# A change to a kernel

A Trainium2 kernel in raw Bass. Each change is traced through the code before it is run; then its result is given, and at the end why.

## The inputs

The reference program's inputs, by name, type and shape:

~~~text
x: float32 [3125, 256]
src: int32 [53125]
dst: int32 [53125]
edge_weight: float32 [53125]
L0_gnn_W: float32 [256, 256]
L0_gnn_bias: float32 [256]
L0_ffn_W_gat: float32 [256, 16]
L0_ffn_att_src: float32 [4, 4]
L0_ffn_att_dst: float32 [4, 4]
L0_ffn_b_gat: float32 [16]
L0_ffn_ln_gamma: float32 [16]
L0_ffn_ln_beta: float32 [16]
L0_ffn_W1: float32 [4, 256, 512]
L0_ffn_b1: float32 [4, 512]
L0_ffn_W2: float32 [4, 512, 256]
L0_ffn_b2: float32 [4, 256]
L0_ffn_edge_index: int32 [2, 32768]
~~~

## The kernel

This version passes the check below. Parts that the changes do not touch are left out, as marked.

~~~python
import concourse.bass as bass
from concourse import mybir
from contextlib import ExitStack
P = 128
class Steps:
    def __init__(self, engine, sem):
        self.engine, self.sem, self.value, self.offset = engine, sem, 0, 0
    def mark(self, instruction):
        self.value += 1
        instruction.then_inc(self.sem, 1)
    def wait(self):
        self.engine.wait_ge(self.sem, self.value + self.offset)
    def done(self, instruction):
        self.mark(instruction)
        self.wait()
    def enter(self, index, per_turn):
        self.begun, self.per_turn, self.offset = self.value, per_turn, index * per_turn
    def leave(self, turns):
        assert self.value == self.begun + self.per_turn, self.value - self.begun
        self.value, self.offset = self.begun + turns * self.per_turn, 0
def gnn_moe_kernel(nc, x, src, dst, edge_weight, W, bias, W_gat, att_src, att_dst, b_gat,
                   ln_gamma, ln_beta, W1, b1, W2, b2, edge_index, out):
    F32, I32, F16, BF16 = mybir.dt.float32, mybir.dt.int32, mybir.dt.float16, mybir.dt.bfloat16
    ALU, ACT, AX = mybir.AluOpType, mybir.ActivationFunctionType, mybir.AxisListType.X
    ds = bass.ds
    N, D = x.shape
    KD = D // P
    NT = -(-N // P)
    N_LAST = N - (NT - 1) * P
    NP_ = NT * P
    E1 = src.shape[0]
    HALF = 13
    G = 2 * HALF
    NG = -(-E1 // (P * G))
    C1 = NG * G
    E1_LAST = E1 - (P - 1) * C1
    U = 8
    K1 = -(-((P * C1 + (P - 1) * NT) // P) // U) * U
    L = -(-(P * G + 2 * (P - 1) * NT) // P // 2) * 2
    EX, _, HID = W1.shape
# ... lines 41 to 43 left out
    ROW = CH + 2 * HEADS
    E2 = edge_index.shape[1]
    C2E = E2 // P
    C2 = NT + C2E
    U2 = 12
    T2 = -(-C2 // U2)
    C2T = T2 * U2
    CG = -(-C2T // NG)
    SUB = 4
    SUBS = U2 // SUB
    LOOPS = -(-NT // U2)
    COUNT_TURNS = 3
    RANK_0 = COUNT_TURNS
    PLACE_TURN = RANK_0 + T2
    MOVE_0 = PLACE_TURN + 1
    MARK_0 = MOVE_0 + T2
    SLOTS = 6
# ... lines 61 to 67 stand in the diff
    MIDDLE = float(NP_ // 2)
    NO_CHUNK = 4096.0
    BLK = 512
    TB = BLK // P
    NBLK = NT // TB
    assert NT == NBLK * TB + 1 and NP_ // 2 <= 2048
    ctx = ExitStack()
    with ctx:
        def sb(name, shape, dt=F32):
            return ctx.enter_context(nc.sbuf_tensor(name, shape, dt))
        def sem(name):
            return ctx.enter_context(nc.semaphore(name))
# ... lines 80 to 85 stand in the diff
        big_w = sb("big_w", [P, 2 * EX * KD * HID])
        big_h = sb("big_h", [P, 2 * KH * BLK])
        big_g = sb("big_g", [P, max(C2G * ROW, (C2T + 1) * NT)])
        big_y = sb("big_y", [P, 2 * TB * D])
        REGION = max(4 * K1 + 9 * C1, (4 * HEADS + 3) * C2)
        region = sb("region", [P, REGION])
        def part(place, start, shape, dt=F32):
            n = 1
            for s in shape:
                n *= s
            words = n if dt in (F32, I32) else -(-n // 2)
            assert start + words <= place.shape[1], (place.shape, start, shape)
            v = place[:, start:start + words]
            if dt is not F32:
                v = v.bitcast(dt)
            if len(shape) == 2:
                v = v.rearrange("p (a b) -> p a b", b=shape[1])
            elif len(shape) == 3:
                v = v.rearrange("p (a b c) -> p a b c", b=shape[1], c=shape[2])
            return v, start + words
        xT, _ = part(big_t, 0, [KD, NP_])
# ... lines 107 to 116 stand in the diff
        V20, _ = part(big_t, 0, [NS, C2])
        W1_sb, n_ = part(big_w, 0, [KD, EX, HID])
# ... lines 119 to 125 stand in the diff
        GT, _ = part(big_g, 0, [C2G, ROW])
        ochunk, n_ = part(big_g, 0, [2, HALF, L])
        pay_oh, n_ = part(big_g, n_, [2, HALF, 2 * L])
        PT, _ = part(big_g, 0, [C2T + 1, NT])
# ... lines 130 to 135 stand in the diff
        pack_i, n_ = part(region, n_, [K1], I32)
        n_sorting = n_
        lane1, n_ = part(region, n_, [C1])
        chunk1, n_ = part(region, n_, [C1])
        payload, n_ = part(region, n_, [2, C1])
        n_ranked = n_
        src1, n_ = part(region, n_, [C1], I32)
        dst1, n_ = part(region, n_, [C1], I32)
        tile1, n_ = part(region, n_, [C1])
# ... lines 145 to 151 stand in the diff
        lane2, n_ = part(region, n_, [C2T + LOOPS * U2])
        col2, n_ = part(region, n_, [C2T + LOOPS * U2])
        tmp2, n_ = part(region, n_, [C2T])
        tmp2i, n_ = part(region, n_, [C2T], I32)
        ad_e, n_ = part(region, 0, [HEADS, C2])
        e_e, n_ = part(region, n_, [HEADS, C2])
        f_e, n_ = part(region, n_, [HEADS, C2])
        s_e, n_ = part(region, n_, [HEADS, C2])
# ... lines 160 to 166 stand in the diff
        iota_k = sb("iota_k", [P, K1])
        iota_p = sb("iota_p", [P, 1])
        first_g, _ = part(big_h, 0, [NT, NG])
        bias_b = sb("bias_b", [P, D])
        w_sb = sb("w_sb", [P, KD, D])
# ... lines 172 to 175 left out
        b2_sb = sb("b2_sb", [EX, D])
# ... lines 177 to 179 left out
        eps_c = sb("eps_c", [P, 1])
        xn = sb("xn", [P, T5, D])
        xnT = sb("xnT", [P, T5, KD, P])
        bucket = sb("bucket", [P, 6, NT])
# ... lines 184 to 195 stand in the diff
        msgs, n_ = part(big_m, 0, [U, D])
        S1, _ = part(big_m, n_, [U, P])
        cnt = [part(big_m, i * NT * NG, [NT, NG])[0] for i in range(6)]
        cnt_i, _ = part(big_m, 6 * NT * NG, [NT, NG], I32)
        by_g = [part(big_y, i * NT * NG, [NG, NT])[0] for i in range(3)]
# ... lines 201 to 210 left out
        key_tile, _ = part(starts, 0, [C2], I32)
        node_sums, n_ = part(big_m, 0, [NT, NS])
        agg, n_ = part(big_m, n_, [NT, CH])
        agg2, n_gT = part(big_m, n_, [NT, CH])
        sc4 = sb("sc4", [P, EX, NT])
        gate = sb("gate", [P, EX, NT])
        rank4 = sb("rank4", [P, EX, NT])
        pair = sb("pair", [P, 6, NT])
# ... lines 219 to 227 stand in the diff
            var_b std_b xn_ready_b xn_T_b xnT_copied_b proj_mm_b proj_taken_b xT_done
# ... lines 229 to 235 stand in the diff
            cols_ready cols_T across_ready across_T exp_in exp_out
            sums_ready sums_sent var_c std_c wexp_in wexp_out
            gate_ready gate_T gate_T_copied gb_mm gb_used y_used out_ready out_sent""".split()
        S = {n: sem(n) for n in names}
        h_sent = [sem(f"h_sent{u}") for u in range(T5)]
# ... lines 241 to 246 stand in the diff
        @block.sync
        def _(sp):
            sp.wait_ge(S["pads_set"], 1)
            for place, array, landed in ((src1, src, "ld_src"), (dst1, dst, "ld_dst"),
                                         (payload[:, 0, :], edge_weight, "ld_wt")):
                sp.dma_start(place[0:P - 1, :], array[0:(P - 1) * C1].rearrange("(p c) -> p c", c=C1)).then_inc(S[landed], 16)
                sp.dma_start(place[P - 1:P, 0:E1_LAST], array[(P - 1) * C1:E1].rearrange("(p c) -> p c", p=1)).then_inc(S[landed], 16)
            sp.dma_start(xs[:, 0:NT - 1, :], x[0:(NT - 1) * P, :].rearrange("(t p) d -> p t d", p=P)).then_inc(S["ld_x"], 16)
            sp.dma_start(xs[0:N_LAST, NT - 1, :], x[(NT - 1) * P:N, :]).then_inc(S["ld_x"], 16)
            sp.dma_start(w_sb[:, :, :], W.rearrange("(k p) n -> p k n", p=P)).then_inc(S["ld_w"], 16)
            sp.dma_start(wgat_sb[:, :, :], W_gat.rearrange("(k p) n -> p k n", p=P)).then_inc(S["ld_w"], 16)
            sp.dma_start(bias_b[:, :], bias.unsqueeze(0).to_broadcast([P, D])).then_inc(S["ld_w"], 16)
            for i, v in enumerate((att_src, att_dst)):
                sp.dma_start(att_b[:, i, :], v.rearrange("h e -> (h e)").unsqueeze(0).to_broadcast([P, CH])).then_inc(S["ld_w"], 16)
            for i, v in enumerate((ln_gamma, ln_beta, b_gat)):
                sp.dma_start(gam_b[:, i, :], v.unsqueeze(0).to_broadcast([P, CH])).then_inc(S["ld_w"], 16)
            with nc.allow_non_contiguous_dma(reason="2048 bias words, once"):
                for e in range(EX):
                    sp.dma_start(b1_sb[:, e, :], b1[e, :].rearrange("(j p) -> p j", p=P)).then_inc(S["ld_w"], 16)
            sp.dma_start(b2_sb[:, :], b2).then_inc(S["ld_w"], 16)
            sp.dma_start(key2[:, NT:C2], edge_index[1, :].rearrange("(p c) -> p c", c=C2E)).then_inc(S["ld_keys"], 16)
            sp.dma_start(src2[:, NT:C2], edge_index[0, :].rearrange("(p c) -> p c", c=C2E)).then_inc(S["ld_keys"], 16)
            with sp.Fori(0, NT // T5) as i:
# ... lines 270 to 275 stand in the diff
                sp.dma_start(W2_sb[:, e, :, :], W2[e, :, :].rearrange("(k p) n -> p k n", p=P)).then_inc(S["ld_ffw"], 16)
            sp.wait_ge(S["table_ready"], 1)
            sp.dma_start(gat_dram.rearrange("(t p) r -> p t r", p=P), GT[:, 0:NT, :]).then_inc(S["table_sent"], 16)
            def store_y(tile0, tiles, e, nth):
                sp.wait_ge(S["y_ready"], nth)
                sp.dma_start(y_dram[ds(tile0 * P, tiles * P), e, :].rearrange("(t p) d -> p t d", p=P),
                             y_sb[:, e % 2, 0:tiles, :]).then_inc(y_stored[e % 2], 16)
            with sp.Fori(0, NBLK) as i:
# ... lines 284 to 287 left out
            sp.wait_ge(S["sums_ready"], 1)
            sp.dma_start(sums_dram.rearrange("(p c) s -> p (c s)", p=P), VS.rearrange("p c s -> p (c s)")).then_inc(S["sums_sent"], 16)
            for s in range(2):
                sp.wait_ge(y_stored[s], 16 * (EX // 2) * (NBLK + 1))
            sp.wait_ge(S["down_mm"], 2 * TB + EX * (NBLK * TB + 1))
            for t in range(NT):
                if t >= 3:
                    sp.wait_ge(S["y_used"], t - 2)
                sp.dma_start(y_in[:, t % 3, :, :], y_dram[t * P:(t + 1) * P, :, :]).then_inc(y_loaded[t % 3], 16)
                if t >= 3:
                    sp.wait_ge(S["out_ready"], t - 2)
                    sp.dma_start(out[(t - 3) * P:(t - 2) * P, :], xs[:, t - 3, :]).then_inc(S["out_sent"], 16)
            for t in range(NT - 3, NT):
                sp.wait_ge(S["out_ready"], t + 1)
                rows = P if t < NT - 1 else N_LAST
                sp.dma_start(out[t * P:t * P + rows, :], xs[0:rows, t, :]).then_inc(S["out_sent"], 16)
            sp.wait_ge(S["out_sent"], 16 * NT)
        @block.gpsimd
        def _(pool):
# ... lines 307 to 312 left out
            steps.mark(pool.memset(ident[:, :], 0.0))
            steps.mark(pool.memset(ones[:, :], 1.0))
            steps.mark(pool.memset(tri[:, :], 1.0))
# ... lines 316 to 318 left out
            for v, pattern, cm in ((iota16[:, :], [[1, 512]], 0), (iota_k[:, :], [[1, K1]], 0), (iota_p[:, :], [[0, 1]], 1)):
                steps.mark(pool.iota(v, pattern=pattern, base=0, channel_multiplier=cm, allow_small_or_imprecise_dtypes=True))
            steps.wait()
            steps.mark(pool.memset(first_g[:, :, 0:1], 0.0))
            steps.mark(pool.affine_select(out=ident[:, :], in_=ident[:, :], compare_op=ALU.not_equal, fill=1.0, base=0,
                                          pattern=[[-1, P]], channel_multiplier=1))
            steps.mark(pool.affine_select(out=tri[:, :], in_=tri[:, :], compare_op=ALU.is_gt, fill=0.0, base=0,
                                          pattern=[[1, P]], channel_multiplier=-1))
# ... lines 327 to 333 stand in the diff
            steps.mark(pool.memset(lo2, -1.0))
            steps.mark(pool.memset(hi2, -1.0))
# ... lines 336 to 344 stand in the diff
            for t in range(NT):
                steps.mark(pool.tensor_scalar(OH[:, :, t], hi2, float(t), None, ALU.is_equal))
            steps.wait()
            pool.nop().then_inc(S["tile_hots_ready"], 1)
            with pool.Fori(0, NG) as g:
                pool.wait_ge(S["hots_used"], g * 2 + 1)
                steps.enter(g, 1)
                steps.done(pool.tensor_copy(lane_now[:, :], lane1[:, ds(g * G, HALF)]))
                steps.leave(NG)
                pool.nop(nofuse=True)
                for c in range(HALF):
                    last = pool.tensor_scalar(olane1[:, 0, c, :], iota_k[:, 0:P], lane_now[:, c:c + 1], None, ALU.is_equal)
                last.then_inc(S["lane_hots_ready"], 1)
            pool.wait_ge(S["edges_ready"], 1)
            for u in range(T5):
                pool.wait_ge(h_sent[u], 16 * (NT // T5))
            def gather_turn(turn, side, slots, rows, numbers, table, free, copied, landed):
                pool.tensor_copy(idx_turn[:, side, 0:slots], numbers[:, ds(turn * slots, slots)]).then_inc(copied, 1)
                pool.wait_ge(copied, turn + 1)
                for u in range(slots):
                    pool.wait_ge(free, turn * slots + (u + 1))
                    pool.nop(nofuse=True)
                    pool.indirect_dma_start(rows[:, u, :], None, table,
                                            bass.IndirectOffsetOnAxis(ap=idx_turn[:, side, u:u + 1], axis=0)).then_inc(landed[u], 16)
# ... lines 369 to 375 left out
            pool.wait_ge(S["slots_free"], U + K1)
# ... lines 377 to 383 left out
        def ln_act(act, which):
            out_rows = (lambda i, u: h_out[:, u, :]) if which == "a" else (lambda i, u: GT[:, ds(i * T5 + u, 1), 0:CH])
            def copy(i, u):
# ... lines 387 to 389 left out
                nc.scalar.activation(xnT[:, u, :, :], view, ACT.Copy).then_inc(S[f"xnT_copied_{which}"], 1)
            def copy_whole(i, u):
                act.wait_ge(S[f"xnT_copied_{which}"], T5 + i * T5 + (u + 1))
                nc.scalar.activation(xT[:, :, ds((i * T5 + u) * P, P)], xnT[:, u, :, :], ACT.Copy).then_inc(S["xT_done"], 1)
            def take(i, u, first):
                act.wait_ge(S[f"proj_mm_{which}"], T5 + i * T5 + (u + 1))
                if which == "a" and not first:
                    act.wait_ge(h_sent[u], i * 16)
                width = D if which == "a" else CH
                nc.scalar.activation(out_rows(i, u), bank[5 + u % 3][:, 0:width], ACT.Copy).then_inc(S[f"proj_taken_{which}"], 1)
            def turn(i, first=False):
                for u in range(T5 + 1):
# ... lines 402 to 405 left out
                    if u:
                        take(i, u - 1, first)
            turn(0, True)
            with act.Fori(1, NT // T5) as i:
                turn(i)
        @block.scalar
        def _(act):
            act.nop().then_inc(S["xnT_copied_a"], T5)
            act.nop().then_inc(S["xnT_copied_b"], T5)
            act.nop().then_inc(S["proj_taken_a"], 2)
# ... lines 416 to 427 stand in the diff
                for u in range(CG):
                    last = nc.scalar.activation(ol1[:, u, :], iota16[:, 0:P], ACT.Square, scale=-1.0, bias=lo2[:, ds(g * CG + u, 1)])
                last.then_inc(S["squares_ready"], 1)
                act.wait_ge(S["squares_ready"], g + 1)
                nc.scalar.activation(ol1, ol1, ACT.Relu, scale=-2.0, bias=ones[:, 0:1]).then_inc(S["ol_ready"], 1)
                act.wait_ge(S["cnt_mm"], g + 2)
                nc.scalar.activation(CT[:, ds(g * CG, CG), :], bank[0][:, 0:CG * NT].rearrange("p (u t) -> p u t", u=CG),
                                     ACT.Copy).then_inc(S["cnt_copied"], 1)
                act.wait_ge(S["hots_used"], 2 + (g + 1) * 2)
                nc.scalar.activation(group_sb[:, :, :], bank[4][:, 0:2 * L].rearrange("p (v l) -> p v l", v=2),
                                     ACT.Copy).then_inc(S["group_copied"], 1)
                act.wait_ge(S["group_T_mm"], g + 1)
# ... lines 440 to 452 stand in the diff
                    for u in range(q * SUB, (q + 1) * SUB):
                        last = nc.scalar.activation(oval2[:, u, :], olane2[:, u, :], ACT.Copy, scale=val2[:, ds(i * U2 + u, 1)])
                    last.then_inc(S["perm_scaled"], 1)
            act.wait_ge(S["var_b"], 1)
            nc.scalar.activation(rstd[:, 1, :], rstd[:, 0, :], ACT.Sqrt).then_inc(S["std_b"], 1)
            ln_act(act, "b")
            def hidden(tokens, e, up_before, down_before):
                act.wait_ge(S["down_mm"], 2 * TB + down_before)
                for j in range(KH):
                    act.wait_ge(S["up_mm"], up_before + (j + 1))
                    nc.scalar.activation(h_ff[:, e % 2, j, 0:tokens], bank[j][:, 0:tokens], ACT.Gelu,
                                         bias=b1_sb[:, e, j:j + 1]).then_inc(S["up_free"], 1)
            def rows(tiles, e, down_before, stored_before):
                if stored_before is not None:
                    act.wait_ge(y_stored[e % 2], stored_before)
                for t in range(tiles):
                    act.wait_ge(S["down_mm"], 2 * TB + down_before + (t + 1))
                    nc.scalar.activation(y_sb[:, e % 2, t, :], bank[4 + t][:, 0:D], ACT.Copy).then_inc(S["down_taken"], 1)
                act.wait_ge(S["down_taken"], TB + down_before + tiles)
                act.nop().then_inc(S["y_ready"], 1)
            def block_act(i, first):
# ... lines 474 to 495 left out
        def ln_pe(pe, which):
            rhs = w_sb if which == "a" else wgat_sb
            width = D if which == "a" else CH
            def transpose(i, u):
                pe.wait_ge(S[f"xn_ready_{which}"], i * T5 + (u + 1))
                pe.wait_ge(S[f"xnT_copied_{which}"], i * T5 + (u + 1))
                for k in range(KD):
                    last = nc.tensor.transpose(bank[u][:, k * P:(k + 1) * P], xn[:, u, k * P:(k + 1) * P], ident[:, :])
                last.then_inc(S[f"xn_T_{which}"], 1)
# ... lines 505 to 511 left out
            with pe.Fori(0, NT // T5) as i:
# ... lines 513 to 519 left out
        def _(pe):
            pe.nop().then_inc(S["xn_T_a"], T5)
            pe.nop().then_inc(S["xn_T_b"], T5)
            pe.nop().then_inc(S["proj_mm_a"], T5)
            pe.nop().then_inc(S["proj_mm_b"], T5)
            pe.nop().then_inc(S["hots_used"], 2)
# ... lines 526 to 532 stand in the diff
            pe.wait_ge(S["counts_ready"], 1)
            flat = cnt[0][:, :, :].rearrange("p b g -> p (b g)")
            nc.tensor.matmul(bank[0][:, 0:NT * NG], tri[:, :], flat, start=True, stop=True)
            nc.tensor.matmul(bank[1][:, 0:NT * NG], ones[:, :], flat, start=True, stop=True).then_inc(S["counts_mm"], 1)
            pe.wait_ge(S["ends_ready"], 1)
            nc.tensor.matmul(bank[2][0:NT, 0:1], bucket[0:1, 3, :], ones[0:1, 0:1], start=True, stop=True).then_inc(S["ends_mm"], 1)
            pe.wait_ge(S["geq_ready"], 1)
# ... lines 540 to 548 stand in the diff
                for u in range(CG):
                    last = nc.tensor.matmul(bank[0][:, u * NT:(u + 1) * NT], ol1[:, u, :],
                                            OH[:, ds(g * CG + u, 1), :].rearrange("p a t -> p (a t)"), start=True, stop=True)
                last.then_inc(S["cnt_mm"], 1)
                pe.wait_ge(S["group_copied"], g + 1)
                pe.wait_ge(S["lane_hots_ready"], g + 1)
# ... lines 555 to 561 left out
                for v in range(2):
                    last = nc.tensor.transpose(bank[5][0:L, v * P:(v + 1) * P], group_sb[:, v, :], ident[:, :])
# ... lines 564 to 566 left out
                for v in range(2):
                    last = nc.tensor.matmul(bank[6 + v][:, 0:K1], group_T[:, v, :], ogc[:, :], start=False, stop=False)
                last.then_inc(S["moved_mm"], 1)
            for v in range(2):
                last = nc.tensor.matmul(bank[6 + v][:, 0:K1], zero_row[:, 0:P], zero_row[:, :], start=False, stop=True)
            last.then_inc(S["moved_all"], 1)
            def sum_chunk(turn, u):
                pe.wait_ge(S["onehot_ready"], turn * U + (u + 1))
                pe.wait_ge(S["agg_free"], turn * U + (u + 1))
                pe.wait_ge(gathered[u], turn * 16 + 16)
                nc.tensor.matmul(agg_bank(u), S1[:, u, :], msgs[:, u, :], start=True, stop=True).then_inc(S["slots_free"], 1)
            def move(k, q, into):
                pe.wait_ge(S["perm_scaled"], k * SUBS + (q + 1))
                for u in range(q * SUB, (q + 1) * SUB):
                    last = nc.tensor.matmul(into[:, 0:C2], oval2[:, u, :], ocol[:, u, :], start=False, stop=False)
                last.then_inc(S["perm_used"], 1)
            pe.wait_ge(S["cnt_copied"], NG + 1)
            for u in range(U):
                sum_chunk(0, u)
            pe.wait_ge(S["tot2_ready"], 1)
            nc.tensor.matmul(bank[2][:, 0:NT], tri[:, :], bucket[:, 0, :], start=True, stop=True)
            nc.tensor.matmul(bank[3][:, 0:NT], ones[:, :], bucket[:, 0, :], start=True, stop=True).then_inc(S["base2_mm"], 1)
# ... lines 589 to 620 stand in the diff
                sum_chunk(PLACE_TURN, u)
            def move_turn(k, into):
                for u in range(U):
                    sum_chunk(k + MOVE_0, u)
                    if u in (3, 5, 7):
                        move(k, (u - 3) // 2, into)
            with pe.Fori(0, T2) as i:
                move_turn(i, bank[2])
            with pe.Fori(T2, T2 + LOOPS) as i:
# ... lines 630 to 633 left out
            pe.wait_ge(S["agg_free"], K1 + AGG)
            pe.wait_ge(S["perm_taken"], 1)
            ln_pe(pe, "b")
            def up(tokens, e, off, up_before):
                for j in range(KH):
                    pe.wait_ge(S["up_free"], up_before + (j + 1))
                    for k in range(KD):
                        last = nc.tensor.matmul(bank[j][:, 0:tokens], W1_sb[:, k, e, j * P:(j + 1) * P],
                                                xT[:, k, ds(off, tokens)], start=(k == 0), stop=(k == KD - 1))
# ... lines 643 to 666 left out
            for q, (k, shift) in enumerate(((HEADS, 0), (HEADS, 0), (HEADS, 1), (NS, 0))):
                pe.wait_ge(S["cols_ready"], q + 1)
                nc.tensor.transpose(bank[0][0:k, 0:P], edge_cols[:, 0, 0:k], ident[:, :])
                nc.tensor.transpose(bank[0][0:k, P:2 * P], edge_cols[:, 1, 0:k], ident[:, :]).then_inc(S["cols_T"], 1)
                pe.wait_ge(S["across_ready"], q + 1)
                nc.tensor.transpose(bank[1][:, 0:k], across[0:k, 2, shift:shift + P], ident[0:k, 0:k]).then_inc(S["across_T"], 1)
            pe.wait_ge(S["gate_ready"], 1)
            for t in range(NT):
                nc.tensor.transpose(bank[2][0:EX, 0:P], gate[:, :, t], ident[:, :]).then_inc(S["gate_T"], 1)
                pe.wait_ge(S["gate_T_copied"], t + 1)
                if t >= 2:
                    pe.wait_ge(S["gb_used"], t - 1)
                nc.tensor.matmul(bank[3 + t % 2][:, 0:D], gT[:, t % 2, :], b2_sb[:, :], start=True, stop=True).then_inc(S["gb_mm"], 1)
        @block.vector
        def _(dve):
# ... lines 682 to 689 stand in the diff
            dve.wait_ge(S["ld_dst"], 32)
            dve.wait_ge(S["ld_wt"], 32)
            steps.mark(V.tensor_copy(payload[:, 1, :], dst1))
            steps.done(V.tensor_single_scalar(tmp1, src1, 7, ALU.logical_shift_right))
# ... lines 694 to 696 left out
            steps.done(V.scalar_tensor_tensor(payload[:, 1, :], payload[:, 1, :], float(P), lane1, ALU.mult, ALU.add))
            with dve.Fori(0, NT // T5) as i:
                steps.enter(i, 2 * T5)
                for u in range(T5):
                    steps.mark(V.tensor_scalar(ind5[:, u, :], tile1, iota_k[:, ds(i * T5 + u, 1)], None, ALU.is_equal))
                steps.wait()
                for u in range(T5):
                    steps.mark(V.tensor_tensor_scan(cum1[:, ds(i * T5 + u, 1), :].rearrange("p a c -> p (a c)"),
                                                    ones[:, 0:1].to_broadcast([P, C1]), ind5[:, u, :], 0.0, ALU.mult, ALU.add))
                steps.wait()
                steps.leave(NT // T5)
            ends = cum1.rearrange("p b (g c) -> p b g c", c=G)[:, :, :, G - 1]
            steps.mark(V.tensor_copy(cnt[0][:, :, 0:1], ends[:, :, 0:1]))
            steps.done(V.tensor_tensor(cnt[0][:, :, 1:NG], ends[:, :, 1:NG], ends[:, :, 0:NG - 1], ALU.subtract))
# ... lines 711 to 757 left out
            V.tensor_scalar(geq[:, :], iota_k[0:NT, :], end_col[:, 0:1], None, ALU.is_ge).then_inc(S["geq_ready"], 1)
# ... lines 759 to 785 left out
            dve.nop().then_inc(S["ranks_done"], 1)
            def layer_norm(which):
# ... lines 788 to 799 left out
                with dve.Fori(0, NT // T5) as i:
                    for u in range(T5):
                        t = ds(i * T5 + u, 1)
                        dve.wait_ge(S[f"xn_T_{which}"], i * T5 + (u + 1))
                        V.tensor_scalar(xn[:, u, :], xs[:, t, :].rearrange("p a d -> p (a d)"),
                                        mv[:, t, 0:1].rearrange("p a s -> p (a s)"), rstd[:, 3, t],
                                        ALU.subtract, ALU.mult).then_inc(S[f"xn_ready_{which}"], 1)
# ... lines 807 to 820 left out
            with dve.Fori(0, NG) as g:
                steps.enter(g, 2)
                for half in range(2):
# ... lines 824 to 833 left out
                    for v in range(2):
                        last = V.tensor_tensor(view[:, :, v, :], ochunk[:, half, :, :], bc(payload[:, v, col], L), ALU.mult)
                    last.then_inc(S["hots_ready"], 1)
                dve.wait_ge(S["moved_mm"], g + 1)
                V.tensor_scalar(ogc[:, :], iota_k[0:L, :], global_chunk[0:L, 2, ds(g, 1)], None, ALU.is_equal).then_inc(S["ogc_ready"], 1)
                steps.leave(NG)
            dve.wait_ge(S["moved_all"], 1)
# ... lines 841 to 846 left out
            def dest_hots(turn, u):
                c = ds(turn * U + u, 1)
                V.tensor_scalar(S1[:, u, :], iota_k[:, 0:P], loc_s[:, c], w_s[:, c], ALU.is_equal, ALU.mult).then_inc(S["onehot_ready"], 1)
            def tiles_of(turn):
                return nc.values_load_multi_w_load_instructions(
                    tile_of_chunk[0:1, ds(turn * U, U)], engines=[mybir.EngineType.DVE], min_val=0, max_val=NT - 1)[1]
            def sum_chunk(turn, tiles, u, last=False):
                dve.wait_ge(S["slots_free"], U + turn * U + (u + 1))
                dve.wait_ge(S["agg_free"], AGG + turn * U + u)
                acc = xs[:, ds(tiles[u], 1), :].rearrange("p a d -> p (a d)")
                V.tensor_tensor(acc, acc, agg_bank(u), ALU.add).then_inc(S["agg_free"], 1)
                if not last:
                    dest_hots(turn + 1, u)
# ... lines 860 to 862 left out
            dve.wait_ge(S["cnt_copied"], NG + 1)
            tiles = tiles_of(0)
            for u in range(U):
                sum_chunk(0, tiles, u)
                if u < NT // T5:
                    some = slice(u * T5, (u + 1) * T5)
                    steps.mark(V.tensor_reduce(tot2[:, some], CT[:, :, some].rearrange("p c t -> p t c"), AX, ALU.add))
                if u == NT // T5 - 1:
                    steps.wait()
                    dve.nop().then_inc(S["tot2_ready"], 1)
            dve.wait_ge(S["base2_mm"], 1)
            steps.done(V.tensor_copy(bucket[:, 2, :], bank[3][:, 0:NT]))
            steps.done(V.tensor_tensor_scan(bucket[:, 3, :], ones[:, 0:NT], bucket[:, 2, :], 0.0, ALU.mult, ALU.add))
            steps.done(V.tensor_tensor(base2, bucket[:, 3, :], bucket[:, 2, :], ALU.subtract))
            steps.done(V.tensor_tensor(base2, base2, bank[2][:, 0:NT], ALU.add))
            steps.done(V.tensor_tensor(bucket[:, 4, :], base2, tot2, ALU.add))
            steps.done(V.tensor_scalar(endpos[:, :], bucket[:, 4, :], 1.0, None, ALU.subtract))
            steps.mark(V.tensor_copy(PT[:, 0, :], base2))
            for turn in range(1, COUNT_TURNS):
                tiles = tiles_of(turn)
                for u in range(U):
                    sum_chunk(turn, tiles, u)
                    for t in range((turn - 1) * U + u, NT, (COUNT_TURNS - 1) * U):
# ... lines 886 to 918 stand in the diff
            steps.done(V.tensor_copy(lane2[:, main], tmp2i))
            steps.done(V.scalar_tensor_tensor(col2[:, main], lane2[:, main], -float(C2), pos2, ALU.mult, ALU.add))
            for test, bound, sign in ((ALU.is_lt, 0.0, 1.0), (ALU.is_ge, float(C2), -1.0)):
                steps.done(V.tensor_scalar(tmp2, col2[:, main], bound, None, test))
                steps.mark(V.scalar_tensor_tensor(lane2[:, main], tmp2, -sign, lane2[:, main], ALU.mult, ALU.add))
                steps.done(V.scalar_tensor_tensor(col2[:, main], tmp2, sign * C2, col2[:, main], ALU.mult, ALU.add))
            again = slice(C2T, C2T + LOOPS * U2)
            steps.mark(V.tensor_copy(lane2[:, again], lane2[:, 0:LOOPS * U2]))
            steps.mark(V.tensor_copy(col2[:, again], col2[:, 0:LOOPS * U2]))
            steps.mark(V.memset(src_sorted[:, :], 0))
            tiles = tiles_of(PLACE_TURN)
            for u in range(U):
                sum_chunk(PLACE_TURN, tiles, u)
            steps.wait()
            def move_hots(k, q):
                dve.wait_ge(S["perm_used"], k * SUBS + (q + 1))
                for u in range(q * SUB, (q + 1) * SUB):
                    V.tensor_scalar(ocol[:, u, :], iota16[:, 0:C2], col2[:, ds(k * U2 + u, 1)], None, ALU.is_equal)
                V.tensor_tensor(olane2[:, q * SUB:(q + 1) * SUB, :], iota16[:, 0:P].unsqueeze(1).to_broadcast([P, SUB, P]),
                                lane2[:, ds(k * U2 + q * SUB, SUB)].unsqueeze(2).to_broadcast([P, SUB, P]),
                                ALU.is_equal).then_inc(S["perm_ready"], 1)
            def move_turn(k, last=False):
                tiles = tiles_of(k + MOVE_0)
# ... lines 942 to 948 left out
            dve.wait_ge(S["agg_free"], AGG + K1)
# ... lines 950 to 961 left out
            with dve.Fori(0, C2G // SLOTS) as i:
                for u in range(SLOTS):
                    dve.wait_ge(gat_in[u], i * 16 + 16)
                    V.tensor_copy(GT[:, ds(i * SLOTS + u, 1), :].rearrange("p a r -> p (a r)"), gat_slot[:, u, :]).then_inc(S["gat_free"], 1)
# ... lines 966 to 1113 left out
~~~

## The check

Each version is built for the chip and then run in the instruction-level simulator with its race detector on. The run must end, and the outputs must be finite and agree with the reference within bounds. A version can fail by a data race, a semaphore race, a deadlock, NaN or inf, wrong values, a read of memory that it has not written, or a refusal by the build. The simulator fills memory that was never written with NaN and refuses most reads of bytes that still belong to an earlier tile.

## Change 1, to the kernel above

~~~diff
--- before.py
+++ after.py
@@ -61,7 +61,7 @@
     C2G = -(-C2 // SLOTS) * SLOTS
     NS = CH + HEADS
     T5 = 5
-    assert CG * NG == C2T and K1 // U == MARK_0 + LOOPS and U2 % SUB == 0 and CG * NT <= 512
+    assert T2 % 2 == 0 and C2T % 3 == 0 and CG * NG == C2T and K1 // U == MARK_0 + LOOPS and U2 % SUB == 0 and CG * NT <= 512
     assert NT % T5 == 0 and P * C2E == E2 and HID % P == 0 and L <= P and 0 < E1_LAST <= C1
     LN_EPS = 1e-5
     BIG = 1e30
@@ -80,6 +80,7 @@
         h_dram = nc.dram_tensor("h_rows", [NP_, D], F32, kind="Internal").ap()
         gat_dram = nc.dram_tensor("gat_rows", [NP_, ROW], F32, kind="Internal").ap()
         sums_dram = nc.dram_tensor("gat_sums", [P * C2, NS], F32, kind="Internal").ap()
+        rows_dram = nc.dram_tensor("gat_key_rows", [C2T, 2, P], F16, kind="Internal").ap()
         y_dram = nc.dram_tensor("expert_rows", [NP_, EX, D], F32, kind="Internal").ap()
         xs = sb("xs", [P, NT, D])
         big_t = sb("big_t", [P, KD * NP_])
@@ -107,10 +108,11 @@
         ind5, n_ = part(big_t, 0, [T5, C1])
         at5, n_ = part(big_t, n_, [T5, C1])
         in5, n_ = part(big_t, n_, [T5, C1])
-        olT, n_ = part(big_t, 0, [U2, P])
-        ol2, n_ = part(big_t, n_, [U2, P], BF16)
-        s_mask, n_ = part(big_t, n_, [U2, P], BF16)
+        rows2, n_ = part(big_t, 0, [2, U2, 2 * P], F16)
+        rows2 = rows2.rearrange("p s u (v e) -> p s u v e", v=2)
+        olT0, n_ = part(big_t, n_, [U2, P])
         rsel, n_ = part(big_t, n_, [U2, NT])
+        same, n_ = part(big_t, n_, [P], F16)
         ocol, n_ = part(big_t, 0, [U2, C2], F16)
         olane2, n_ = part(big_t, n_, [U2, P], F16)
         oval2, n_ = part(big_t, n_, [U2, P], F16)
@@ -119,7 +121,10 @@
         W2_sb, _ = part(big_w, n_, [EX, KH, D])
         cum1, _ = part(big_w, 0, [NT, C1], F16)
         OH, n_ = part(big_w, 0, [C2T, NT], BF16)
-        CT, _ = part(big_w, n_, [C2T, NT], BF16)
+        CT, n_ = part(big_w, n_, [C2T, NT], BF16)
+        TK = C2T // 3
+        key_rows, _ = part(big_w, n_, [3, 2 * P], F16)
+        key_rows = key_rows.rearrange("p b (v e) -> p b v e", v=2)[0:TK, :, :, :]
         VS, _ = part(big_w, 0, [C2, NS])
         h_ff, _ = part(big_h, 0, [2, KH, BLK])
         olane1, _ = part(big_h, 0, [2, HALF, P])
@@ -130,6 +135,7 @@
         y_sb, _ = part(big_y, 0, [2, TB * D])
         y_sb = y_sb.rearrange("p s (t d) -> p s t d", d=D)
         h_out, _ = part(big_y, 0, [T5, D])
+        olT = (olT0, part(big_y, 0, [U2, P])[0])
         idx_s, n_ = part(region, 0, [K1], I32)
         w_s, n_ = part(region, n_, [K1])
         loc_s, n_ = part(region, n_, [K1])
@@ -145,7 +151,7 @@
         place1, n_ = part(region, n_, [C1])
         tmp1, n_ = part(region, n_, [C1], I32)
         ol1, n_ = part(region, n_ranked, [CG, P], BF16)
-        lo2, n_ = part(region, n_, [C2T + U2])
+        lo2, n_ = part(region, n_, [C2T])
         hi2, n_ = part(region, n_, [C2T])
         val2, n_ = part(region, n_, [C2T + LOOPS * U2])
         pos2, n_ = part(region, n_sorting, [C2T])
@@ -160,7 +166,7 @@
         keep, n_ = part(region, n_, [C2])
         drop_f, n_ = part(region, n_, [C2])
         drop_r, n_ = part(region, n_, [C2])
-        ident, ident_b = sb("ident", [P, P]), sb("ident_b", [P, P], BF16)
+        ident = sb("ident", [P, P])
         tri = sb("tri", [P, P])
         ones = sb("ones", [P, P])
         iota16 = sb("iota16", [P, 512], F16)
@@ -184,12 +190,15 @@
         bucket_i = sb("bucket_i", [P, NT], I32)
         global_chunk = sb("global_chunk", [P, 3, NG])
         ogc = sb("ogc", [L, K1])
+        keyc2 = sb("keyc2", [P, C2T])
+        rank2 = sb("rank2", [P, C2T])
+        tri16 = sb("tri16", [P, P], F16)
         lane_now = sb("lane_now", [P, HALF])
         group_sb = sb("group_sb", [P, 2, L])
         group_T = sb("group_T", [L, 2, P])
         zero_row = sb("zero_row", [1, K1])
         end_col = sb("end_col", [NT, 1])
-        geq = sb("geq", [NT, K1])
+        geq = ogc[0:NT, :]
         tile_of_chunk = sb("tile_of_chunk", [1, K1], I32)
         idx_turn = sb("idx_turn", [P, 2, U], I32)
         big_m = sb("big_m", [P, U * (D + P)])
@@ -219,9 +228,9 @@
         gT = part(big_m, n_gT, [2, P])[0][0:EX, :, :]
         y_in = part(big_h, 0, [3, EX * D])[0].rearrange("p s (e d) -> p s e d", d=D)
         bank = [ctx.enter_context(nc.psum_tensor(f"bank{i}", [P, 512], F32)) for i in range(8)]
-        AGG = 2
+        AGG = 4
         def agg_bank(u):
-            return bank[u % AGG][:, 0:D]
+            return bank[(0, 1, 4, 5)[u % AGG]][:, 0:D]
         names = """ld_src ld_dst ld_wt ld_x ld_w ld_keys ld_ffw pads_set consts dve_step pool_step
             counts_ready counts_mm ends_ready ends_mm geq_ready geq_mm
             var_a std_a xn_ready_a xn_T_a xnT_copied_a proj_mm_a proj_taken_a
@@ -229,7 +238,7 @@
             hots_ready hots_used group_copied group_T_mm group_T_copied ogc_ready moved_mm
             moved_all edges_ready onehot_ready slots_free idx_copied idx_read agg_free
             ranks_done lane_hots_ready keys_ready tile_hots_ready squares_ready ol_ready cnt_mm cnt_copied tot2_ready base2_mm
-            ol2_ready ol2_T olT_copied s_mm s_masked r_mm r_used
+            keys_T keys_T_copied key_rows_sent olT_squares olT_ready ranked r_mm r_used
             perm_ready perm_scaled perm_used perm_mm perm_taken
             table_ready table_sent gat_free gat_idx_copied gat_idx_read
             up_mm up_free down_mm down_taken y_ready
@@ -241,6 +250,7 @@
         gathered = [sem(f"gathered{u}") for u in range(U)]
         gat_in = [sem(f"gat_in{u}") for u in range(SLOTS)]
         y_stored = [sem(f"y_stored{s}") for s in range(2)]
+        rows_landed = [sem(f"rows_landed{s}") for s in range(2)]
         y_loaded = [sem(f"y_loaded{s}") for s in range(3)]
         sums_in = sem("sums_in")
         block = ctx.enter_context(nc.Block())
@@ -270,6 +280,20 @@
                 for u in range(T5):
                     sp.wait_ge(S["proj_taken_a"], 2 + i * T5 + (u + 1))
                     sp.dma_start(h_dram[ds((i * T5 + u) * P, P), :], h_out[:, u, :]).then_inc(h_sent[u], 16)
+            sp.wait_ge(S["keys_T_copied"], 6)
+            sp.dma_start(rows_dram.rearrange("(b c) v e -> c b v e", b=3), key_rows[:, :, :, :]).then_inc(S["key_rows_sent"], 16)
+            sp.wait_ge(S["key_rows_sent"], 16)
+            sp.wait_ge(S["moved_all"], 1)
+            def load_rows(k, side):
+                sp.dma_start(rows2[:, side, :, :, :], rows_dram[ds(k * U2, U2), :, :].unsqueeze(0).to_broadcast([P, U2, 2, P])
+                             ).then_inc(rows_landed[side], 16)
+            for side in range(2):
+                load_rows(side, side)
+            with sp.Fori(1, T2 // 2) as i:
+                for side in range(2):
+                    sp.wait_ge(S["ranked"], i * 2 + side - 1)
+                    sp.wait_ge(S["olT_ready"], i * 2 + side - 1)
+                    load_rows(i * 2 + side, side)
             sp.wait_ge(S["perm_taken"], 1)
             for e in range(EX):
                 sp.dma_start(W1_sb[:, :, e, :], W1[e, :, :].rearrange("(k p) n -> p k n", p=P)).then_inc(S["ld_ffw"], 16)
@@ -327,7 +351,9 @@
             steps.mark(pool.iota(key2[:, 0:NT], pattern=[[P, NT]], base=0, channel_multiplier=1))
             steps.mark(pool.iota(src2[:, 0:NT], pattern=[[P, NT]], base=0, channel_multiplier=1))
             steps.wait()
-            steps.done(pool.tensor_copy(ident_b[:, :], ident[:, :]))
+            steps.done(pool.memset(tri16[:, :], 1.0))
+            steps.done(pool.affine_select(out=tri16[:, :], in_=tri16[:, :], compare_op=ALU.is_gt, fill=0.0, base=0,
+                                          pattern=[[-1, P]], channel_multiplier=1))
             pool.nop().then_inc(S["consts"], 1)
             pool.wait_ge(S["ranks_done"], 1)
             pool.wait_ge(S["ld_keys"], 32)
@@ -336,9 +362,12 @@
             steps.mark(pool.memset(val2, 0.0))
             steps.wait()
             steps.mark(pool.tensor_copy(lo2[:, 0:C2], key2[:, :]))
+            steps.mark(pool.memset(keyc2[:, :], 0.0))
             steps.mark(pool.tensor_copy(hi2[:, 0:C2], key_tile))
             steps.mark(pool.tensor_scalar(val2[:, 0:C2], src2[:, :], MIDDLE, None, ALU.subtract))
             steps.wait()
+            steps.done(pool.tensor_scalar(keyc2[:, 0:C2], hi2[:, 0:C2], float(P), MIDDLE, ALU.mult, ALU.subtract))
+            steps.mark(pool.tensor_tensor(keyc2[:, 0:C2], keyc2[:, 0:C2], lo2[:, 0:C2], ALU.add))
             steps.mark(pool.memset(val2[:, C2T:C2T + NT], 1.0))
             steps.wait()
             pool.nop().then_inc(S["keys_ready"], 1)
@@ -416,12 +445,14 @@
             act.nop().then_inc(S["proj_taken_b"], 2)
             act.nop().then_inc(S["group_copied"], 1)
             act.nop().then_inc(S["cnt_copied"], 1)
-            act.nop().then_inc(S["olT_copied"], 1)
             act.nop().then_inc(S["up_free"], KH)
             act.nop().then_inc(S["down_taken"], TB)
             act.wait_ge(S["var_a"], 1)
             nc.scalar.activation(rstd[:, 1, :], rstd[:, 0, :], ACT.Sqrt).then_inc(S["std_a"], 1)
             ln_act(act, "a")
+            for n in range(6):
+                act.wait_ge(S["keys_T"], n + 1)
+                nc.scalar.activation(key_rows[:, n // 2, n % 2, :], bank[n][0:TK, 0:P], ACT.Copy).then_inc(S["keys_T_copied"], 1)
             act.wait_ge(S["keys_ready"], 1)
             with act.Fori(0, NG) as g:
                 act.wait_ge(S["cnt_mm"], g + 1)
@@ -440,13 +471,21 @@
                 act.wait_ge(S["moved_mm"], g + 1)
                 nc.scalar.activation(group_T[:, :, :], bank[5][0:L, 0:2 * P].rearrange("p (v l) -> p v l", v=2),
                                      ACT.Copy).then_inc(S["group_T_copied"], 1)
-            with act.Fori(0, T2) as i:
-                act.wait_ge(S["ol2_T"], i + 1)
-                act.wait_ge(S["r_mm"], i + 1)
-                for b, n in enumerate((8, U2 - 8)):
-                    last = nc.scalar.activation(olT[:, 8 * b:8 * b + n, :],
-                                                bank[2 + b][:, :].bitcast(BF16)[:, 0:n * P].rearrange("p (u e) -> p u e", u=n), ACT.Copy)
-                last.then_inc(S["olT_copied"], 1)
+            def row_hots(i, side, first):
+                k = i * 2 + side
+                act.wait_ge(rows_landed[side], i * 16 + 16)
+                if not first:
+                    act.wait_ge(S["r_mm"], k - 1)
+                nc.scalar.activation(olT[side], rows2[:, side, :, 0, :], ACT.Square, scale=-1.0, bias=iota_p[:, 0:1]).then_inc(S["olT_squares"], 1)
+                act.wait_ge(S["olT_squares"], k + 1)
+                nc.scalar.activation(olT[side], olT[side], ACT.Relu, scale=-2.0, bias=ones[:, 0:1]).then_inc(S["olT_ready"], 1)
+            for u in range(T5):
+                act.wait_ge(h_sent[u], 16 * (NT // T5))
+            for side in range(2):
+                row_hots(0, side, True)
+            with act.Fori(1, T2 // 2) as i:
+                for side in range(2):
+                    row_hots(i, side, False)
             with act.Fori(0, T2 + LOOPS) as i:
                 for q in range(SUBS):
                     act.wait_ge(S["perm_ready"], i * SUBS + (q + 1))
@@ -526,7 +565,6 @@
             pe.nop().then_inc(S["moved_mm"], 1)
             pe.nop().then_inc(S["slots_free"], U)
             pe.nop().then_inc(S["cnt_mm"], 1)
-            pe.nop().then_inc(S["r_mm"], 1)
             pe.nop().then_inc(S["perm_used"], SUBS)
             pe.nop().then_inc(S["down_mm"], 2 * TB)
             pe.wait_ge(S["consts"], 1)
@@ -540,9 +578,13 @@
             nc.tensor.matmul(bank[3][0:1, 0:K1], ones[0:NT, 0:1], geq[:, :], start=True, stop=True).then_inc(S["geq_mm"], 1)
             pe.wait_ge(S["ld_w"], 16 * (8 + EX + 1))
             ln_pe(pe, "a")
+            pe.wait_ge(S["keys_ready"], 1)
+            for n in range(6):
+                nc.tensor.transpose(bank[n][0:TK, 0:P], (lo2, keyc2)[n % 2][:, n // 2 * TK:(n // 2 + 1) * TK], ident[:, :]).then_inc(S["keys_T"], 1)
             for v in range(2):
                 nc.tensor.matmul(bank[6 + v][:, 0:K1], zero_row[:, 0:P], zero_row[:, :], start=True, stop=False)
             pe.wait_ge(S["tile_hots_ready"], 1)
+            pe.wait_ge(S["keys_T_copied"], 6)
             with pe.Fori(0, NG) as g:
                 pe.wait_ge(S["ol_ready"], g + 1)
                 pe.wait_ge(S["cnt_copied"], g + 1)
@@ -589,32 +631,20 @@
             with pe.Fori(1, COUNT_TURNS) as i:
                 for u in range(U):
                     sum_chunk(i, u)
-            olT_b = olT.rearrange("p u e -> p (u e)").bitcast(BF16).rearrange("p (u e two) -> p u e two", u=U2, two=2)
-            with pe.Fori(0, T2) as i:
-                pe.wait_ge(S["ol2_ready"], i + 1)
-                pe.wait_ge(S["olT_copied"], i + 1)
-                for u in range(U2):
-                    last = nc.tensor.transpose(bank[2 + u // 8][:, :].bitcast(BF16)[:, (u % 8) * P:(u % 8 + 1) * P], ol2[:, u, :], ident_b[:, :])
-                last.then_inc(S["ol2_T"], 1)
-                for u in range(3):
-                    sum_chunk(i + RANK_0, u)
-                pe.wait_ge(S["olT_copied"], i + 2)
-                pe.wait_ge(S["s_masked"], i + 1)
-                for u in range(U2):
-                    rows = olT_b[:, u, :, 1]
-                    last = nc.tensor.matmul(bank[4 + u // 4][:, (u % 4) * P:(u % 4 + 1) * P], rows, rows, start=True, stop=True)
-                last.then_inc(S["s_mm"], 1)
-                for u in range(3, 6):
-                    sum_chunk(i + RANK_0, u)
-                pe.wait_ge(S["s_masked"], i + 2)
-                pe.wait_ge(S["r_used"], i + 1)
-                for u in range(U2):
-                    r = bank[7][:, u * NT:(u + 1) * NT]
-                    nc.tensor.matmul(r, olT[:, u, :], PT[:, ds(i * U2 + u, 1), :].rearrange("p a t -> p (a t)"), start=True, stop=False)
-                    last = nc.tensor.matmul(r, s_mask[:, u, :], OH[:, ds(i * U2 + u, 1), :].rearrange("p a t -> p (a t)"), start=False, stop=True)
-                last.then_inc(S["r_mm"], 1)
-                for u in range(6, U):
-                    sum_chunk(i + RANK_0, u)
+            def rank_turn(i, side):
+                k = i * 2 + side
+                for u in range(U):
+                    sum_chunk(k + RANK_0, u)
+                    if u == 0:
+                        pe.wait_ge(S["olT_ready"], k + 1)
+                        pe.wait_ge(S["r_used"], k + 1)
+                        for c in range(U2):
+                            last = nc.tensor.matmul(bank[6 + side][:, c * NT:(c + 1) * NT], olT[side][:, c, :],
+                                                    PT[:, ds(k * U2 + c, 1), :].rearrange("p a t -> p (a t)"), start=True, stop=True)
+                        last.then_inc(S["r_mm"], 1)
+            with pe.Fori(0, T2 // 2) as i:
+                for side in range(2):
+                    rank_turn(i, side)
             for b in range(2):
                 nc.tensor.matmul(bank[2 + b][:, 0:C2], zero_row[:, 0:P], zero_row[:, 0:C2], start=True, stop=False)
             for u in range(U):
@@ -682,8 +712,7 @@
             steps = Steps(dve, S["dve_step"])
             V = nc.vector
             dve.nop().then_inc(S["agg_free"], AGG)
-            dve.nop().then_inc(S["r_used"], 1)
-            dve.nop().then_inc(S["s_masked"], 1)
+            dve.nop().then_inc(S["r_used"], 2)
             dve.nop().then_inc(S["gat_free"], SLOTS)
             dve.wait_ge(S["consts"], 1)
             dve.wait_ge(S["ld_src"], 32)
@@ -886,33 +915,29 @@
                         steps.mark(V.tensor_tensor_scan(PT[:, 1:C2T + 1, t], ones[:, 0:1].to_broadcast([P, C2T]), CT[:, :, t],
                                                         bucket[:, 1, t:t + 1], ALU.mult, ALU.add))
             steps.wait()
-            def row_one_hots(k):
-                V.tensor_tensor(ol2, iota16[:, 0:P].unsqueeze(1).to_broadcast([P, U2, P]),
-                                lo2[:, ds(k * U2, U2)].unsqueeze(2).to_broadcast([P, U2, P]), ALU.is_equal).then_inc(S["ol2_ready"], 1)
-            row_one_hots(0)
-            with dve.Fori(0, T2) as i:
-                steps.enter(i, 1)
-                tiles = tiles_of(i + RANK_0)
+            def rank_turn(i, side):
+                k = i * 2 + side
+                tiles = tiles_of(k + RANK_0)
+                dve.wait_ge(rows_landed[side], i * 16 + 16)
                 for u in range(U):
-                    sum_chunk(i + RANK_0, tiles, u)
-                    if u in (3, 4, 5):
-                        if u == 3:
-                            dve.wait_ge(S["s_mm"], i + 1)
-                            dve.wait_ge(S["r_mm"], i + 1)
-                        b = u - 3
-                        last = V.tensor_tensor(s_mask[:, 4 * b:4 * b + 4, :], bank[4 + b][:, :].rearrange("p (u e) -> p u e", u=4),
-                                               tri[:, :].unsqueeze(1).to_broadcast([P, 4, P]), ALU.mult)
-                        if u == 5:
-                            last.then_inc(S["s_masked"], 1)
-                    if u == 6:
-                        dve.wait_ge(S["ol2_T"], i + 1)
-                        row_one_hots(i + 1)
-                dve.wait_ge(S["r_mm"], i + 2)
-                steps.done(V.tensor_tensor(rsel, bank[7][:, 0:U2 * NT].rearrange("p (u t) -> p u t", u=U2),
-                                           OH[:, ds(i * U2, U2), :], ALU.mult))
-                V.tensor_reduce(pos2[:, ds(i * U2, U2)], rsel, AX, ALU.add).then_inc(S["r_used"], 1)
-                steps.leave(T2)
-            dve.wait_ge(S["r_used"], T2 + 1)
+                    sum_chunk(k + RANK_0, tiles, u)
+                    for c in range(2 * u, min(2 * u + 2, U2)):
+                        last = V.scalar_tensor_tensor(same, rows2[:, side, c, 1, :], keyc2[:, ds(k * U2 + c, 1)], tri16[:, :],
+                                                      ALU.is_equal, ALU.mult, accum_out=rank2[:, ds(k * U2 + c, 1)])
+                        if c == U2 - 1:
+                            last.then_inc(S["ranked"], 1)
+                dve.wait_ge(S["r_mm"], k + 1)
+                steps.done(V.tensor_tensor(rsel, bank[6 + side][:, 0:U2 * NT].rearrange("p (u t) -> p u t", u=U2),
+                                           OH[:, ds(k * U2, U2), :], ALU.mult))
+                V.tensor_reduce(pos2[:, ds(k * U2, U2)], rsel, AX, ALU.add).then_inc(S["r_used"], 1)
+            with dve.Fori(0, T2 // 2) as i:
+                steps.enter(i, 2)
+                for side in range(2):
+                    rank_turn(i, side)
+                steps.leave(T2 // 2)
+            dve.wait_ge(S["r_used"], T2 + 2)
+            dve.wait_ge(S["ranked"], T2)
+            steps.done(V.tensor_tensor(pos2, pos2, rank2[:, :], ALU.add))
             main = slice(0, C2T)
             steps.done(V.tensor_scalar(tmp2, pos2, 1.0 / C2, 0.5 / C2 - 0.5, ALU.mult, ALU.add))
             steps.done(V.tensor_copy(tmp2i, tmp2))
~~~

### Trace

**Step 1. The diff, in order.**
- Asserts: T2 even, C2T divisible by 3.
- `rows_dram`: a new DRAM tensor.
- big_t: `rows2` (two sides), `olT0`, `rsel`, `same`. `ol2` and `s_mask` go.
- big_w: `key_rows` behind `CT`. big_y: the second `olT`.
- `lo2` shrinks by U2. `ident_b` is removed. `keyc2`, `rank2` and `tri16` are new. `geq` becomes a view of `ogc`.
- AGG goes from 2 to 4, on banks 0, 1, 4, 5.
- Semaphores: `keys_T`, `keys_T_copied`, `key_rows_sent`, `olT_squares`, `olT_ready`, `ranked`, `rows_landed[2]`.
- sync: one store, then row loads. gpsimd: `tri16`, `keyc2`. scalar: 6 copies, `row_hots`. tensor: 6 transposes, new rank turns on banks 6 and 7. vector: `rank_turn` and the final add.

**Step 2. Arithmetic.** `tri16` keeps 1 where p - e > 0. `scalar_tensor_tensor` compares key e with the key of partition p and multiplies by the mask. Its row sum counts earlier equal keys, as the old `tri`-masked product did. Keys are tile*128 + lane - MIDDLE, and `NP_ // 2 <= 2048` keeps them exact in F16. `same` holds 0 or 1, and the sum goes to F32 `rank2`. `olT` is relu(1 - 2(p - row)^2), which is 1 only when row == p. Its contraction with PT picks PT[row(e), t].

**Step 3. Do pads change?** Columns C2..C2T have lo2 = -1, hi2 = -1 and keyc2 = 0. Their olT is 0 and OH is 0, but `rank2` is 0..127 where the old position was 0. The final add gives small finite positions. `val2` is 0 in those columns, so the moves add 0. The second pass copies only the first LOOPS*U2 columns. Harmless.

**Step 4. keyc2 before its readers.** `memset(keyc2)` is marked, then `steps.wait()`, then the `done` multiply, then the add and the `val2` memset, then `steps.wait()`, then `keys_ready`. PE waits on `keys_ready` before its transposes. DVE reads keyc2 after `rows_landed`, which lies behind `keys_T_copied`. Closed.

**Step 5. Key transposes on banks 0 to 5.** ACT's last `take` calls read banks 7, 5 and 6 (u = 2, 3, 4). Could transpose n = 5 meet the read of bank 5? The end of `ln_pe` is left out. The earlier version wrote banks 6 and 7 straight after `ln_pe`, so an order had to exist against the u = 4 take of bank 6; ACT is strict FIFO, so that order also covers u = 3. This rests partly on unprinted lines. Before the group loop PE waits `keys_T_copied >= 6`, and the two zero matmuls between touch only 6 and 7. K1 = 8(4 + 2*T2 + LOOPS) must fit a 512-word bank, so TK = 4*T2 is under 128.

**Step 6. Key rows to DRAM and back.** Row b*TK + c matches the slice n//2 = b. SP waits `keys_T_copied >= 6`, stores, waits for 16, then waits `moved_all`, then loads. Load 2 waits ranked >= 1 and olT_ready >= 1; load T2-1 waits T2-2 of each. Both readers of a side have finished, and each has passed its `rows_landed` wait, so one DMA at a time increments each semaphore. ACT and DVE wait i*16 + 16: 16, 32, and so on. Correct.

**Step 7. olT and banks 6, 7.** ACT at k = 2 waits r_mm >= 1, so turn 0's matmuls are over; the priming of r_mm is gone, consistently. The Relu waits olT_squares >= k + 1. PE waits r_used >= k + 1 with 2 primed: k = 0 and 1 pass, k = 2 needs turn 0's reduce. DVE waits r_mm >= k + 1. Before turn 0, DVE has read the moved sums in banks 6 and 7, since the chunk matmuls need `onehot_ready` built from them.

**Step 8. rsel across turns.** Turn k overwrites rsel after the reduce of turn k-1. PE's r_used wait proves only turn k-2. Does anything cover the rest? Turn k's adds follow that reduce on the FIFO Vector queue, and DVE waits for `agg_free` from them before writing rsel. Covered by queue completion order.

**Step 9. `same`.** Successive instructions overwrite `same` with no wait between. Nothing reads it. Each write follows another on one Vector queue, which the Trainium skill calls strict FIFO; its same-engine warning measures stale reads after writes, not two writes. The strictest reading by a detector remains a risk. `rank2` itself is read after `ranked >= T2`, so that read-after-write is closed.

**Step 10. AGG = 4.** Chunk n on PE needs n - 3 adds complete, which frees chunk n - 4's bank. Bank 0 is free through `cnt_copied >= NG+1`; banks 4 and 5 must have been copied for `group_sb` and `group_T` to feed the last moved matmuls, whose waits are partly unprinted. Banks 2 and 3 keep base2 and the moves. `K1 + AGG` closes before `ln_pe` b.

**Step 11. Aliases.** rows2 and olT0 replace ind5, at5 and in5, whose use ends before `ranks_done`, hence before `keys_ready`. `ocol` later overwrites rows2: DVE has waited the last r_mm, which needed the last `olT_ready`, and the last `ranked`. The big_y olT overlies `h_out`; ACT waits every `h_sent` in full. `key_rows` is overwritten only by weight loads behind `perm_taken`. `geq` in `ogc`: NT rows fit, and ogc's first write is after the tile table, which consumes the geq matmul; that wait is left out.

**Step 12. Deadlock and build.** PE's turn k needs olT_ready k+1, which needs load k, which needs ranked k-1, from DVE's turn k-2. No cycle. ld_keys is issued before SP's new waits. `enter(i, 2)` matches one `done` per side. ACT's inputs, F16 with an F32 bias, are legal. All DVE SBUF operands start at partition 0. One more `tiles_of` call exists in the rank loop; registers are not shown exhausted. The fixed SBUF tensors grow little, since ident_b and geq leave.

**Step 13. Weighing.** No printed line leads to a failure. The riskiest new access is the reload of `rows2` under two readers, closed by `sp.wait_ge(S["ranked"], i * 2 + side - 1)` with its `olT_ready` twin. Remaining doubt lies in the repeated `same` writes and the unprinted end of `ln_pe`. The forecast is that the version will pass.

Verdict before the run: it passes the check (chance of passing: 77 in 100).

### Result

The version failed with a data race.

~~~text
RaceCondition: Single-core race (core 0)
READ(big_g) without proper synchronization with prior op WRITE(big_g) which is DVE instruction #497, but this READ is only synchronized with DVE instructions through #495.
Prior Instruction I-4368 : DVE TensorScalarPtr out=[dt.float32@big_g_set+37:[[7225, 128], [25, 288]]] in=[dt.float32@ones_set:[[128, 128], [0, 288]], dt.float32@bucket_set+37:[[150, 128], [1, 1]], dt.bfloat16@big_w_set+7212:[[16384, 128], [25, 288]]] op0=AluOpType.mult reverse0=False op1=AluOpType.add reverse1=False apply_transpose=False is_tensor_scalar_addr=False is_scalar_tensor_tensor=True is_tensor_tensor_scan=True negate_second_output=False  update:S[dve_step]++1
Current Instruction I-2237 :  PE Matmult out=[dt.float32@bank6_set+25:[[512, 128], [1, 25]]] in=[dt.float32@big_g_set:R[PE_tmp_2235][[7225, 128], [1, 25]], dt.float32@big_t_set+3200:[[6400, 128], [1, 128]]] start_tensor_calc=True stop_tensor_calc=True tile_size=(128, 128) tile_position=(0, 0) 
~~~

## Trying a fix

The Matmult on `bank6_set+25` is rank turn 0's second (c = 1). It reads row 1 of `PT`; the scan writing `big_g_set+37` is column t = 12, issued after `sum_chunk(2, tiles, 4)`. Before that read, PE's chunk 24 needs `agg_free` 25, four of them primed, so adds only through chunk 20. That add, then a one-hot, then the scan match #495 and #497. DVE's `steps.wait()` tells PE nothing. The old `ol2_ready` came after it; the change removed that signal, and `r_used` is primed with 2 at the start of the vector block. PE needs a signal sent once all scans have completed. Moving the priming behind `steps.wait()` supplies it through PE's existing `r_used` wait, without another semaphore, and covers every column and both sides.

~~~diff
--- before.py
+++ after.py
@@ -713,5 +713,4 @@
             V = nc.vector
             dve.nop().then_inc(S["agg_free"], AGG)
-            dve.nop().then_inc(S["r_used"], 2)
             dve.nop().then_inc(S["gat_free"], SLOTS)
             dve.wait_ge(S["consts"], 1)
@@ -916,4 +915,5 @@
                                                         bucket[:, 1, t:t + 1], ALU.mult, ALU.add))
             steps.wait()
+            dve.nop().then_inc(S["r_used"], 2)
             def rank_turn(i, side):
                 k = i * 2 + side
~~~

PE's turn 0 now needs `r_used` 1, sent only after every `PT` scan has completed; later turns follow it. All counts stay the same, including `T2 + 2`. No cycle arises: DVE reaches the `nop` with chunks 0 to 23, all issued by PE before this wait. The main risk is a fault hidden so far, above all the back-to-back writes of `same` or the accumulated `rank2` columns, neither of which the failed run had necessarily reached. Chance of passing: 80 in 100.

The patched version failed with a data race.

~~~text
RaceCondition: Single-core race (core 0)
WRITE(big_t) without proper synchronization with prior op WRITE(big_t) which is DVE instruction #509, but this WRITE is only synchronized with DVE instructions through #506.
Prior Instruction I-4532 : DVE TensorScalarPtr out=[dt.float16@big_t_set+9816:[[12800, 128], [1, 128]], dt.float32@rank2_set:R[DVE_tmp_4530][[288, 128], [1, 1]]] in=[dt.float16@big_t_set+128:[[12800, 128], [1, 128]], dt.float32@keyc2_set:R[DVE_tmp_4533][[288, 128], [1, 1]], dt.float16@tri16_set:[[128, 128], [1, 128]]] op0=AluOpType.is_equal reverse0=False op1=AluOpType.mult reverse1=False apply_transpose=False is_tensor_scalar_addr=False is_scalar_tensor_tensor=True is_tensor_tensor_scan=False negate_second_output=False 
[cut]
~~~

### A second try, on top of the first

The first fault is gone; another that it hid now shows. Prior #509 reads `big_t_set+128`, the `rows2` row of side 0, c = 0, and writes `same` at `big_t_set+9816`. The message's current instruction is cut, but the counts point to c = 1. After the `steps.wait()` that covers scan #506 come add #507, one-hot #508 and #509; c = 2 would first wait for #507. Between the two instructions of one `u` nothing waits, and both write the single `same`. For these two writes the check does not take queue order as completion. Step 9 of the trace named this risk. The repair must wait for the earlier write or separate the destinations. Twelve rows, one per c, separate them inside a turn; between turns, `steps.done` on `rsel` waits behind all twelve writes.

~~~diff
--- before.py
+++ after.py
@@ -113,5 +113,5 @@
         olT0, n_ = part(big_t, n_, [U2, P])
         rsel, n_ = part(big_t, n_, [U2, NT])
-        same, n_ = part(big_t, n_, [P], F16)
+        same, n_ = part(big_t, n_, [U2, P], F16)
         ocol, n_ = part(big_t, 0, [U2, C2], F16)
         olane2, n_ = part(big_t, n_, [U2, P], F16)
@@ -923,5 +923,5 @@
                     sum_chunk(k + RANK_0, tiles, u)
                     for c in range(2 * u, min(2 * u + 2, U2)):
-                        last = V.scalar_tensor_tensor(same, rows2[:, side, c, 1, :], keyc2[:, ds(k * U2 + c, 1)], tri16[:, :],
+                        last = V.scalar_tensor_tensor(same[:, c, :], rows2[:, side, c, 1, :], keyc2[:, ds(k * U2 + c, 1)], tri16[:, :],
                                                       ALU.is_equal, ALU.mult, accum_out=rank2[:, ds(k * U2 + c, 1)])
                         if c == U2 - 1:
~~~

Each of the twelve writes in a turn now has its own row, and the `rsel` wait closes reuse by the next turn. `same` starts at word 4908 and grows to 768 words, ending at 5676 of 6400 in `big_t`; no step count changes. The `rank2` columns were distinct already. What remains is a later fault not yet reached, in the row reloads, the alternating banks or the final add, whose printed waits all appear closed. Chance of passing: 83 in 100.

The patched version passed the check.

The runs confirm both faults: moving the priming removed the race on `PT`, and separate rows of `same` removed the race that it had hidden; the patched version was not run on a chip. The last patch cures its fault by ending the shared destination, without a wait. It gives up 704 further words of `big_t` and no part of the change. Nothing in the printed code reads `same`, so no output rested on the order of its writes; this patch removes an overlap that the check refuses, while the first removed a read that could have taken unfinished values.

## Why change 1 failed

A read needs a wait that covers completion of the write on the other engine; the first message states it. Before the change `ol2_ready`, first raised behind `steps.wait()`, gave it. The Trainium skill's architecture overview also calls unsynchronised access to the same memory by parallel engines a real hazard, so a chip could multiply stale `PT` values (not run).

The second message names the write of `same` for c = 0 as the prior one, and its current instruction is cut. By the counts, and by the patch that passes, that instruction is the next write of `same`. The check thus holds two writes of the Vector engine to the same bytes to the same rule, even where nothing reads them.

The trace in hindsight. No step asked who completes `PT` before its first read. Step 7 quoted `r_mm`, `olT_squares` and `r_used`, which cover `olT` and banks 6 and 7, and left the matmul's other operand, `PT[:, ds(k * U2 + c, 1), :]`, untested.

The removed block held `pe.wait_ge(S["ol2_ready"], i + 1)`, and the diff alone showed that nothing replaced it on the first trip. Step 10's own formula, n - 3 adds, gives 21 for chunk 24 and shows the remaining scans uncovered. Step 13's "No printed line leads to a failure" is thus false.

Step 9's doubt over `same` was sound. The first message did not name it, but the run of the first try did, and the patched version passes with a row for each c. The step saw the repeated write and left it as a risk, though each `u` from 0 to 5 issues two such writes with no wait between them.

To carry over. When a change deletes a cross-engine wait along with the buffer it named, list every other write the wait also ordered, and check each operand of the surviving matmuls against the waits that remain on the first trip. To pass this check, Vector writes of a scratch tile to the same bytes need a wait or an explicit drain that covers the earlier write, or separate places, even on the one Vector queue and even where nothing reads the tile.
